# A change to a kernel

A Trainium2 kernel in raw Bass. Each change is traced through the code before it is run; then its result is given, and at the end why.

## The inputs

From the reference program:

~~~python
kernel_name = 'mk_xattn_ffn_d1_seqx_r8_46d296'
~~~

The reference program's inputs, by name, type and shape:

~~~text
x: float32 [4, 256, 128]
ctx_1024: float32 [4, 1601, 128]
L0_xattn_Wq: float32 [128, 128]
L0_xattn_bq: float32 [128]
L0_xattn_Wk: float32 [128, 128]
L0_xattn_bk: float32 [128]
L0_xattn_Wv: float32 [128, 128]
L0_xattn_bv: float32 [128]
L0_ffn_router_weight: float32 [8, 128]
L0_ffn_router_bias: float32 [8]
L0_ffn_gate_up_proj: float32 [8, 128, 512]
L0_ffn_gate_up_bias: float32 [8, 512]
L0_ffn_down_proj: float32 [8, 256, 128]
L0_ffn_down_bias: float32 [8, 128]
~~~

## The kernel

This version passes the check below. Parts that the changes do not touch are left out, as marked.

~~~python
import numpy as np
import concourse.bass as bass
from concourse import mybir
from contextlib import ExitStack
F32 = mybir.dt.float32
F32R = mybir.dt.float32r
ALU = mybir.AluOpType
ACT = mybir.ActivationFunctionType
AX = mybir.AxisListType
BATCHES, QUERIES, DIM = 4, 256, 128
KEYS = 1601
EXPERTS, HIDDEN, TOP_K = 8, 256, 2
P = 128
TILES = BATCHES * QUERIES // P
TPB = QUERIES // P
KT_FULL = KEYS // P
KT = KT_FULL + 1
K_REST = KEYS - KT_FULL * P
KEYS_EVEN = KEYS + KEYS % 2
# ... lines 20 to 25 left out
SCORE_CHUNKS = [(c * _CW, _CW, _CW) for c in range(3)] + [(3 * _CW, KEYS - 3 * _CW, KEYS_EVEN - 3 * _CW)]
NCH = len(SCORE_CHUNKS)
PREP = [(0, 2), (2, 3), (5, 3)]
CTX_GROUPS = [(t, min(4, KT - t)) for t in range(0, KT, 4)]
PT_GROUPS = [(t, min(2, KT - t)) for t in range(0, KT, 2)]
PAIRS = EXPERTS // 2
HALF = TILES // 2
HTOK = HALF * P
STEPS = 2 * EXPERTS
# ... lines 35 to 53 stand in the diff
            return es.enter_context(nc.sbuf_tensor(name, shape, dt))
        def sem(name):
# ... lines 56 to 71 stand in the diff
        ident = sb("ident", [P, P])
        before = sb("before", [P, EXPERTS, EXPERTS])
        minus_half = sb("minus_half", [P, TILES])
        e_base = sb("e_base", [P, HALF * EXPERTS])
# ... lines 76 to 81 left out
        mv2 = sb("mv2", [P, TILES, 2])
        ve2 = sb("ve2", [P, TILES])
        rstd2 = sb("rstd2", [P, TILES])
        xn2 = sb("xn2", [P, TILES, DIM])
        xT = sb("xT", [P, TILES * P])
        qT = sb("qT", [P, TILES * P])
# ... lines 88 to 99 left out
        oT = sb("oT", [P, TPB * P])
        xb = sb("xb", [P, TILES, DIM])
        x1 = sb("x1", [P, TILES, DIM])
        x2_hi = sb("x2_hi", [P, TILES * P], F32R)
        x2_lo = sb("x2_lo", [P, TILES * P], F32R)
        wr_hi = sb("wr_hi", [P, EXPERTS], F32R)
        wr_lo = sb("wr_lo", [P, EXPERTS], F32R)
        logit = sb("logit", [P, TILES, EXPERTS])
        lmax = sb("lmax", [P, TILES])
        ex = sb("ex", [P, TILES, EXPERTS])
# ... lines 110 to 115 left out
        w_scaled = sb("w_scaled", [P, TILES * EXPERTS])
# ... lines 117 to 121 left out
        act_t = [old[:].rearrange("p (c t) -> p c t", c=2) for old in (xT, qT)]
        y_sb = xn2[:].rearrange("p (k t) d -> p k (t d)", k=2)
        out_sb = xn
        S = [es.enter_context(nc.psum_tensor(f"S{i}", [P, 512], F32)) for i in range(4)]
        T = [es.enter_context(nc.psum_tensor(f"T{i}", [P, 512], F32)) for i in range(2)]
# ... lines 127 to 135 stand in the diff
        var2_ready, rstd2_ready, xn2_ready = sem("var2_ready"), sem("rstd2_ready"), sem("xn2_ready")
        xT_done, xT_copied, q_done, q_copied = sem("xT_done"), sem("xT_copied"), sem("q_done"), sem("q_copied")
        g_done, g_hi_ready, g_lo_ready, clip_ready = sem("g_done"), sem("g_hi_ready"), sem("g_lo_ready"), sem("clip_ready")
        t_done, t_free = [sem("t_done0"), sem("t_done1")], [sem("t_free0"), sem("t_free1")]
        ct_hi_ready = sem("ct_hi_ready")
        s_done, s_free = sem("s_done"), sem("s_free")
        negmax_ready, clipped, p_ready = sem("negmax_ready"), sem("clipped"), sem("p_ready")
        o_done, oT_copied, v_done, x1_ready = sem("o_done"), sem("oT_copied"), sem("v_done"), sem("x1_ready")
        xb_ready, inv_ready = sem("xb_ready"), sem("inv_ready")
        x2_done, x2_hi_ready, x2_lo_ready = sem("x2_done"), sem("x2_hi_ready"), sem("x2_lo_ready")
        r_done, logit_ready, ldiff_ready, exp_ready = sem("r_done"), sem("logit_ready"), sem("ldiff_ready"), sem("exp_ready")
        route_ready = sem("route_ready")
        chain = sem("chain")
        w_ready = sem("w_ready")
        w_hi_ready = sem("w_hi_ready")
        gub1_ready = sem("gub1_ready")
# ... lines 152 to 157 stand in the diff
        out_v = out.rearrange("b (t p) d -> p (b t) d", p=P)
        SETUP_CONSTS = 6
# ... lines 160 to 177 stand in the diff
            nc.gpsimd.memset(minus_half[:], -0.5).then_inc(const_ready, 1)
            pool.wait_ge(const_ready, 2)
            nc.gpsimd.affine_select(out=ident[:], in_=ident[:], compare_op=ALU.not_equal, fill=1.0, base=0,
                                    pattern=[[-1, P]], channel_multiplier=1).then_inc(const_ready, 1)
            def inverse_root(dst, src, n, ready, k, then):
                pool.wait_ge(ready, k)
                nc.gpsimd.tensor_tensor(dst, src, minus_half[:, 0:n], ALU.pow).then_inc(then, 1)
            inverse_root(rstd[:, 0:TPB], ve[:, 0:TPB], TPB, var_ready, 1, rstd_ready)
            inverse_root(rstd[:, TPB:TILES], ve[:, TPB:TILES], TILES - TPB, var_ready, 2, rstd_ready)
            nc.gpsimd.memset(e_base[:], E_BASE).then_inc(const_ready, 1)
            nc.gpsimd.memset(before[:], 1.0).then_inc(const_ready, 1)
# ... lines 189 to 196 stand in the diff
                inverse_root(rstd2[:, s], ve2[:, s], TPB, var2_ready, b + 1, rstd2_ready)
            pool.wait_ge(ldiff_ready, 2)
            nc.gpsimd.tensor_tensor(ex[:, HALF:TILES, :], e_base[:].rearrange("p (t e) -> p t e", e=EXPERTS),
                                    logit[:, HALF:TILES, :], ALU.pow).then_inc(exp_ready, 1)
            def add_expert(step, k):
                _, h = PAIR_STEPS[k]
                pool.wait_ge(y_scaled, step + 1)
                acc = x1[:, h * HALF:(h + 1) * HALF, :].rearrange("p t d -> p (t d)")
                if not isinstance(step, int) or step >= 1:
                    pool.wait_ge(y_added, step)
# ... lines 207 to 226 stand in the diff
                t0, n = PREP[j]
                act.wait_ge(q_done, j + 1)
                act.wait_ge(bq_scaled, 1)
                nc.scalar.activation(qT[:, t0 * P:(t0 + n) * P], M[:, 0:n * P], ACT.Identity, bias=bqs_sb[:],
                                     scale=SCALE).then_inc(q_copied, 1)
            def copy_xT(j):
                t0, n = PREP[j]
                act.wait_ge(xT_done, j + 1)
                nc.scalar.activation(xT[:, t0 * P:(t0 + n) * P], M[:, 0:n * P], ACT.Copy).then_inc(xT_copied, 1)
            def split_g(j):
                t0, n = PREP[j]
                act.wait_ge(g_done, j + 1)
                nc.scalar.activation(g_hi[:, t0 * P:(t0 + n) * P], M[:, 0:n * P], ACT.Copy).then_inc(g_hi_ready, 1)
            def split_ctx(b, g):
                t0, n = CTX_GROUPS[g]
                bank, before_it = T_USE["ctx", b, g]
# ... lines 243 to 251 left out
            def copy_pT(b, g):
                t0, n = PT_GROUPS[g]
                bank, before_it = T_USE["pt", b, g]
                rows = P if t0 < KT_FULL else K_REST
                act.wait_ge(t_done[bank], before_it + 1)
                nc.scalar.activation(pT[0:rows, t0:t0 + n, :].rearrange("p t q -> p (t q)"), T[bank][0:rows, 0:n * TPB * P],
                                     ACT.Copy).then_inc(t_free[bank], 1)
            def copy_oT(b):
                act.wait_ge(o_done, b + 1)
                nc.scalar.activation(oT[:], O[:, 0:TPB * P], ACT.Copy).then_inc(oT_copied, 1)
            def split_x2(b):
                act.wait_ge(x2_done, b + 1)
                nc.scalar.activation(x2_hi[:, b * QUERIES:(b + 1) * QUERIES], M[:, 0:QUERIES], ACT.Copy).then_inc(x2_hi_ready, 1)
            copy_xT(0)
            split_ctx(0, 0)
            split_ctx(0, 1)
            evict_q(0)
            split_ctx(0, 2)
# ... lines 270 to 281 stand in the diff
                    split_ctx(b + 1, 2)
# ... lines 283 to 309 stand in the diff
                    if not isinstance(step, int) or step >= 2:
                        act.wait_ge(act_ready, step * 2 - 2)
                    nc.scalar.activation(up[:, k % 2, ih, :], S[2 * ih + 1][:], ACT.Identity,
                                         bias=gub1_sb[:, bass.ds(col + 2 + ih, 1)]).then_inc(up_copied, 1)
                    act.wait_ge(gate_copied, step * 2 + ih + 1)
                    nc.scalar.activation(gate[:, k % 2, ih, :], gate[:, k % 2, ih, :], ACT.Silu,
                                         scale=ALPHA).then_inc(silu_ready, 1)
            def scale_y(step, k, e):
                _, h = PAIR_STEPS[k]
                act.wait_ge(y_done, step + 1)
                if not isinstance(step, int) or step >= 2:
                    act.wait_ge(y_added, step - 1)
                for t in range(HALF):
                    n = h * HALF + t
# ... lines 324 to 331 stand in the diff
                e, h = PAIR_STEPS[k]
                act.wait_ge(route_ready, h + 1)
                scale_y(k, k, e)
                s = k + 2
                expert(s, s % 4, (s // 4 * 2 + PAIR_STEPS[s % 4][0]) * 4)
            with act.Fori(1, PAIRS - 1) as i:
                for k in range(4):
                    scale_y(i * 4 + k, k, i * 2 + PAIR_STEPS[k][0])
                    s = k + 2
# ... lines 341 to 347 stand in the diff
                if k == 0:
                    for h, bank in enumerate((O, M)):
                        act.wait_ge(wT_done, h + 1)
                        nc.scalar.activation(wT[:, h * HTOK:(h + 1) * HTOK], bank[0:EXPERTS, :], ACT.Copy).then_inc(wT_copied, 1)
        @block.vector
        def _(dve):
            links = [0]
            def link(ins):
                links[0] += 1
                ins.then_inc(chain, 1)
                dve.wait_ge(chain, links[0])
            def moments(src, st, m, v, t0, n, then):
                for t in range(t0, t0 + n):
                    ins = nc.vector.bn_stats(st[:, t, :], src[:, t, :])
# ... lines 362 to 366 left out
            def normalise(dst, src, m, r, t0, n, ready, k, then):
                dve.wait_ge(ready, k)
                for t in range(t0, t0 + n):
                    ins = nc.vector.tensor_scalar(dst[:, t, :], src[:, t, :], m[:, t, 0:1], r[:, t:t + 1],
                                                  ALU.subtract, ALU.mult)
                ins.then_inc(then, 1)
            def split_g(j):
                t0, n = PREP[j]
                s = slice(t0 * P, (t0 + n) * P)
                dve.wait_ge(g_hi_ready, j + 1)
                nc.vector.tensor_tensor(g_lo[:, s], M[:, 0:n * P], g_hi[:, s].bitcast(F32), ALU.subtract)
                nc.vector.tensor_scalar(clip_hi[:, t0:t0 + n], M[:, 3 * P:3 * P + n], -1.0, CLIP, ALU.mult, ALU.add)
                nc.vector.tensor_scalar(row_max[:, t0:t0 + n, NCH], M[:, 3 * P:3 * P + n], -1.0, -CLIP,
                                        ALU.mult, ALU.add).then_inc(g_lo_ready, 1)
            def split_ctx(b, g):
                t0, n = CTX_GROUPS[g]
                bank, _ = T_USE["ctx", b, g]
                w = min(n * P, KEYS - t0 * P)
                s = slice(t0 * P, t0 * P + w)
# ... lines 386 to 392 stand in the diff
                    if b >= 1:
                        dve.wait_ge(p_ready, n - TPB + 1)
                for c in chunks:
                    c0, w, _ = SCORE_CHUNKS[c]
                    dve.wait_ge(s_done, n * NCH + c + 1)
# ... lines 398 to 403 stand in the diff
                                            ALU.max).then_inc(clipped, 1)
            def residual(b):
                s = slice(b * TPB, (b + 1) * TPB)
                dve.wait_ge(p_ready, (b + 1) * TPB)
                link(nc.vector.reciprocal(inv_sum[:, s], row_sum[:, s]))
                dve.wait_ge(v_done, b + 1)
                dve.wait_ge(xb_ready, 1)
                for q in range(TPB):
                    n = b * TPB + q
# ... lines 413 to 418 stand in the diff
                s = slice(b * QUERIES, (b + 1) * QUERIES)
                dve.wait_ge(x2_hi_ready, b + 1)
                nc.vector.tensor_tensor(x2_lo[:, s], M[:, 0:QUERIES], x2_hi[:, s].bitcast(F32),
                                        ALU.subtract).then_inc(x2_lo_ready, 1)
# ... lines 423 to 431 stand in the diff
                dve.wait_ge(logit_ready, (h + 1) * HALF // TPB)
                link(nc.vector.tensor_reduce(lmax[:, s], logit[:, s, :], AX.X, ALU.max))
                nc.vector.tensor_tensor(logit[:, s, :], logit[:, s, :], lmax[:, s].unsqueeze(2).to_broadcast(over),
                                        ALU.subtract).then_inc(ldiff_ready, 1)
            def route(h):
                s = slice(h * HALF, (h + 1) * HALF)
                dve.wait_ge(exp_ready, h + 1)
# ... lines 439 to 455 left out
            def split_w(e, buf):
# ... lines 457 to 459 left out
                nc.vector.tensor_tensor(w_lo[buf][:], src, w_hi[buf][:].bitcast(F32), ALU.subtract).then_inc(w_ready, 1)
            def prep_of(n):
                return next(j for j, (t0, m) in enumerate(PREP) if t0 <= n < t0 + m)
            for i in range(2):
                nc.vector.memset(ct_hi[i][:, KEYS:KEYS_EVEN].bitcast(F32), 0.0)
                ins = nc.vector.memset(ct_lo[i][:, KEYS:KEYS_EVEN].bitcast(F32), 0.0)
            nc.vector.memset(inv_sum[:, 0:1], 0.0).then_inc(pad_ready, 1)
# ... lines 467 to 473 stand in the diff
            split_ctx(0, 0)
            split_ctx(0, 1)
            normalise(xn, x_sb, mv, rstd, *PREP[1], rstd_ready, 2, xn_ready)
            split_ctx(0, 2)
# ... lines 478 to 519 stand in the diff
                    nc.vector.tensor_scalar(gate[:, k % 2, ih, :], S[2 * ih][:], gub_sb[:, bass.ds(col + ih, 1)], LIMIT,
                                            ALU.add, ALU.min).then_inc(gate_copied, 1)
                    dve.wait_ge(up_copied, step * 2 + ih + 1)
                    nc.vector.tensor_scalar(up[:, k % 2, ih, :], up[:, k % 2, ih, :], 1.0 + LIMIT, 1.0 - LIMIT,
                                            ALU.min, ALU.max).then_inc(up_clipped, 1)
                if split is not None:
                    dve.wait_ge(gu_done, step * 4 + 4)
                    split_w(split, k % 2)
                for ih in range(2):
                    dve.wait_ge(up_clipped, step * 2 + ih + 1)
                    dve.wait_ge(silu_ready, step * 2 + ih + 1)
                    if not isinstance(step, int) or step >= 2:
# ... lines 532 to 538 stand in the diff
            add_router_bias(last)
            route_differences(1)
            expert(2, 2, 0, split=2)
            route(1)
            expert(3, 3, 4, split=3)
            with dve.Fori(1, PAIRS - 1) as i:
                for k in range(4):
                    e, h = PAIR_STEPS[k]
                    expert(i * 4 + k, k, i * 8 + e * 4, split=i * 2 + 2 + e if h == 1 else None)
            i = PAIRS - 1
            for k in range(4):
# ... lines 550 to 559 stand in the diff
                nc.tensor.matmul(dst, a_hi, b_hi, start=True, stop=False)
                nc.tensor.matmul(dst, a_hi, b_lo, start=False, stop=False)
                return nc.tensor.matmul(dst, a_lo, b_hi, start=False, stop=True)
            def transpose_xn(j):
# ... lines 564 to 569 left out
                for t in range(n):
                    ins = nc.tensor.transpose(M[:, t * P:(t + 1) * P], xn[:, t0 + t, :], ident[:])
# ... lines 572 to 584 stand in the diff
                ins.then_inc(g_done, 1)
            def transpose_ctx(b, g):
                t0, n = CTX_GROUPS[g]
                bank, before_it = T_USE["ctx", b, g]
                pe.wait_ge(ctx_in_s[b], 32)
                if before_it:
                    pe.wait_ge(t_free[bank], before_it)
                for t in range(t0, t0 + n):
                    rows = P if t < KT_FULL else K_REST
                    ins = nc.tensor.transpose(T[bank][:, (t - t0) * P:(t - t0) * P + rows], ctx_sb[b][0:rows, t, :],
                                              ident[0:rows, 0:rows])
                ins.then_inc(t_done[bank], 1)
            def scores(b, q, chunks):
# ... lines 598 to 612 left out
            def transpose_p(b, g):
                t0, n = PT_GROUPS[g]
                bank, before_it = T_USE["pt", b, g]
                pe.wait_ge(p_ready, (b + 1) * TPB)
                pe.wait_ge(t_free[bank], before_it)
                for t in range(t0, t0 + n):
                    rows = P if t < KT_FULL else K_REST
                    for q in range(TPB):
                        at = ((t - t0) * TPB + q) * P
                        ins = nc.tensor.transpose(T[bank][0:rows, at:at + P], pr[:, b % 2, q, t * P:t * P + rows], ident[:])
                ins.then_inc(t_done[bank], 1)
            def weighted_sum(b, g):
                t0, n = PT_GROUPS[g]
                bank, before_it = T_USE["pt", b, g]
                pe.wait_ge(t_free[bank], before_it + 1)
                if g == 0 and b:
                    pe.wait_ge(x1_ready, b)
                for t in range(t0, t0 + n):
                    rows = P if t < KT_FULL else K_REST
                    ins = nc.tensor.matmul(O[:, 0:TPB * P], ctx_sb[b][0:rows, t, :], pT[0:rows, t, :],
                                           start=(t == 0), stop=(t == KT - 1))
# ... lines 634 to 643 stand in the diff
                if b:
                    pe.wait_ge(logit_ready, b)
                for q in range(TPB):
                    ins = nc.tensor.transpose(M[:, q * P:(q + 1) * P], xn2[:, b * TPB + q, :], ident[:])
                ins.then_inc(x2_done, 1)
            def router(b):
                pe.wait_ge(x2_lo_ready, b + 1)
                for q in range(TPB):
                    tok = slice((b * TPB + q) * P, (b * TPB + q + 1) * P)
                    ins = three(M[:, q * EXPERTS:(q + 1) * EXPERTS], x2_hi[:, tok], x2_lo[:, tok], wr_hi[:], wr_lo[:])
                ins.then_inc(r_done, 1)
            transpose_xn(0)
            transpose_ctx(0, 0)
            transpose_ctx(0, 1)
            project_q(0)
# ... lines 659 to 706 stand in the diff
                buf = k % 2
                if ih == 0:
                    pe.wait_ge(w_ready, loads)
                for part in range(2):
                    if isinstance(step, int) and step == 0:
                        if ih == 0 and part == 0:
                            pe.wait_ge(s_free, TILES * NCH)
                    else:
# ... lines 715 to 721 stand in the diff
                    pe.wait_ge(y_scaled, step - 1)
                for t in range(HALF):
# ... lines 724 to 742 stand in the diff
            with pe.Fori(1, PAIRS - 1) as i:
                for k in range(4):
                    down(i * 4 + k, k, i * 2 + PAIR_STEPS[k][0])
                    s = k + 2
                    for ih in range(2):
# ... lines 748 to 754 stand in the diff
                        gate_up(i * 4 + s, s, ih, i * 2 + PAIR_STEPS[s][0] + 1)
                if k == 0:
                    pe.wait_ge(logit_ready, BATCHES)
                    pe.wait_ge(route_ready, 2)
                    for h, bank in enumerate((O, M)):
                        for t in range(HALF):
# ... lines 761 to 767 stand in the diff
                            n = h * HALF + t
                            ins = nc.tensor.matmul(bank[:, t * DIM:(t + 1) * DIM], wT[:, n * P:(n + 1) * P], db_sb[:],
                                                   start=True, stop=True)
                        ins.then_inc(db_done, 1)
def kernel(x, ctx_1024, L0_xattn_Wq, L0_xattn_bq, L0_xattn_Wk, L0_xattn_bk, L0_xattn_Wv, L0_xattn_bv,
           L0_ffn_router_weight, L0_ffn_router_bias, L0_ffn_gate_up_proj, L0_ffn_gate_up_bias,
           L0_ffn_down_proj, L0_ffn_down_bias):
    import concourse.bacc as bacc
# ... lines 776 to 788 stand in the diff
    out = nc.dram_tensor("out_x", (BATCHES, QUERIES, DIM), F32, kind="ExternalOutput").ap()
    build(nc, *args, out)
    r = run_bass_kernel_spmd(nc, [arrays], core_ids=[0])
    return r.results[0]["out_x"]
~~~

## The check

Each version is built for the chip and then run in the instruction-level simulator with its race detector on. The run must end, and the outputs must be finite and agree with the reference within bounds. A version can fail by a data race, a semaphore race, a deadlock, NaN or inf, wrong values, a read of memory that it has not written, or a refusal by the build. The simulator fills memory that was never written with NaN and refuses most reads of bytes that still belong to an earlier tile. The race detector takes semaphore waits and drains, with what follows from them, as order. Queue order serves between TensorE's matmuls and transposes, except in the row-tile case below; on another engine it does not order a compute instruction's write after an earlier compute instruction's read, whatever the distance. It also counts as data races, when nothing orders them, two engines on one PSUM bank and 32-partition quadrant, reads included; two matmuls from different row tiles of one tiling mode into one bank and quadrant; and two Pool instructions in which different Q7 cores both read or both write the same 16 partitions, the cores being counted from each operand's start partition. A wait on an engine's compute instruction covers its earlier compute instructions. Most reads of SBUF or PSUM bytes last written under another tensor's name are refused, padding included.

## Change 1, to the kernel above

~~~diff
--- before.py
+++ after.py
@@ -35,19 +35,17 @@
 PAIR_STEPS = [(0, 0), (1, 0), (0, 1), (1, 1)]
 def _transpose_bank_uses():
     order = [("ctx", 0, g) for g in range(len(CTX_GROUPS))]
-    for b in range(BATCHES):
-        if b + 1 < BATCHES:
-            order += [("ctx", b + 1, g) for g in range(len(CTX_GROUPS))]
-        if b >= 1:
-            order += [("pt", b - 1, g) for g in range(len(PT_GROUPS))]
-    order += [("pt", BATCHES - 1, g) for g in range(len(PT_GROUPS))]
+    for b in range(BATCHES + 1):
+        for ctx_part, pt_part in (((0, 1), (0, 1, 2, 3)), ((2, 3), (4, 5, 6))):
+            order += [("ctx", b + 1, g) for g in ctx_part if b + 1 < BATCHES]
+            order += [("pt", b - 1, g) for g in pt_part if b >= 1]
     seen, found = [0, 0], {}
     for kind, b, g in order:
         found[kind, b, g] = (g % 2, seen[g % 2])
         seen[g % 2] += 1
     return found, seen
 T_USE, T_TOTAL = _transpose_bank_uses()
-def build(nc, x, ctx_in, wq, wkT, bqk, wv, bv, wrT, rb, gu, gub, dn, db, out):
+def build(nc, x, ctx_in, att_w, more_w, rows, gu, dn, db, out):
     es = ExitStack()
     with es:
         def sb(name, shape, dt=F32):
@@ -56,16 +54,14 @@
             return es.enter_context(nc.semaphore(name))
         x_sb = sb("x_sb", [P, TILES, DIM])
         ctx_sb = [sb(f"ctx_sb{b}", [P, KT, DIM]) for b in range(BATCHES)]
-        wq_sb = sb("wq_sb", [P, DIM])
-        wkT_sb = sb("wkT_sb", [P, DIM])
-        bqk_sb = sb("bqk_sb", [P, 2])
-        wv_sb = sb("wv_sb", [P, DIM])
+        att_sb = sb("att_sb", [P, 2 * DIM + 2])
+        wq_sb, wkT_sb, bqk_sb = att_sb[:, 0:DIM], att_sb[:, DIM:2 * DIM], att_sb[:, 2 * DIM:2 * DIM + 2]
+        more_sb = sb("more_sb", [P, DIM + EXPERTS + EXPERTS * 4])
+        wv_sb, wr_sb, gub_sb = more_sb[:, 0:DIM], more_sb[:, DIM:DIM + EXPERTS], more_sb[:, DIM + EXPERTS:]
+        rows_sb = sb("rows_sb", [P, DIM + EXPERTS])
+        bv_sb, rb_sb = rows_sb[:, 0:DIM], rows_sb[:, DIM:DIM + EXPERTS]
         bqs_sb = sb("bqs_sb", [P, 1])
-        bv_sb = sb("bv_sb", [P, DIM])
-        wr_sb = sb("wr_sb", [P, EXPERTS])
-        rb_sb = sb("rb_sb", [P, EXPERTS])
         gu_sb = sb("gu_sb", [P, EXPERTS * 2 * HIDDEN])
-        gub_sb = sb("gub_sb", [P, EXPERTS * 4])
         gub1_sb = sb("gub1_sb", [P, EXPERTS * 4])
         dn_sb = sb("dn_sb", [P, EXPERTS * 2 * DIM])
         db_sb = sb("db_sb", [EXPERTS, DIM])
@@ -127,9 +123,9 @@
         O = es.enter_context(nc.psum_tensor("O", [P, 512], F32))
         M = es.enter_context(nc.psum_tensor("M", [P, 512], F32))
         bq_scaled = sem("bq_scaled")
-        x0_in, x1_in, qk_in, route_in = sem("x0_in"), sem("x1_in"), sem("qk_in"), sem("route_in")
+        x0_in, x1_in, att_in, more_in = sem("x0_in"), sem("x1_in"), sem("att_in"), sem("more_in")
         ctx_in_s = [sem(f"ctx_in{b}") for b in range(BATCHES)]
-        v_in, gu_in, dn_in, out_done = sem("v_in"), sem("gu_in"), sem("dn_in"), sem("out_done")
+        rows_in, db_in, gu_in, dn_in, out_done = sem("rows_in"), sem("db_in"), sem("gu_in"), sem("dn_in"), sem("out_done")
         const_ready = sem("const_ready")
         pad_ready = sem("pad_ready")
         var_ready, rstd_ready, xn_ready = sem("var_ready"), sem("rstd_ready"), sem("xn_ready")
@@ -152,6 +148,7 @@
         gu_done, gate_copied, up_copied = sem("gu_done"), sem("gate_copied"), sem("up_copied")
         silu_ready, up_clipped, act_ready = sem("silu_ready"), sem("up_clipped"), sem("act_ready")
         y_done, y_scaled, y_added = sem("y_done"), sem("y_scaled"), sem("y_added")
+        bias_added, y_tile_done = sem("bias_added"), sem("y_tile_done")
         wT_done, wT_copied, db_done, out_ready = sem("wT_done"), sem("wT_copied"), sem("db_done"), sem("out_ready")
         block = es.enter_context(nc.Block())
         x_v = x.rearrange("b (t p) d -> p (b t) d", p=P)
@@ -160,18 +157,24 @@
         @block.sync
         def _(sp):
             sp.dma_start(x_sb[:, 0:TPB], x_v[:, 0:TPB]).then_inc(x0_in, 16)
-            sp.dma_start(x_sb[:, TPB:TILES], x_v[:, TPB:TILES]).then_inc(x1_in, 16)
             for b in range(BATCHES):
                 sp.dma_start(ctx_sb[b][:, 0:KT_FULL, :],
                              ctx_in[b, 0:KT_FULL * P, :].rearrange("(p t) d -> p t d", t=KT_FULL)).then_inc(ctx_in_s[b], 16)
                 sp.dma_start(ctx_sb[b][0:K_REST, KT_FULL, :], ctx_in[b, KT_FULL * P:KEYS, :]).then_inc(ctx_in_s[b], 16)
+                if b == 0:
+                    sp.dma_start(x_sb[:, TPB:TILES], x_v[:, TPB:TILES]).then_inc(x1_in, 16)
+                    sp.dma_start(rows_sb[:], rows.partition_broadcast(P)).then_inc(rows_in, 16)
+                    sp.dma_start(more_sb[:], more_w).then_inc(more_in, 16)
             sp.dma_start(gu_sb[:].rearrange("p (e n) -> p e n", e=EXPERTS), gu.rearrange("e h n -> h e n")).then_inc(gu_in, 16)
             sp.dma_start(dn_sb[:].rearrange("p (e c h) -> p e c h", e=EXPERTS, c=2),
                          dn.rearrange("e (c p) h -> p e c h", p=P)).then_inc(dn_in, 16)
-            for h in range(2):
-                sp.wait_ge(out_ready, h + 1)
-                sp.dma_start(out_v[:, h * HALF:(h + 1) * HALF], out_sb[:, h * HALF:(h + 1) * HALF]).then_inc(out_done, 16)
-            sp.wait_ge(out_done, 32)
+            sp.dma_start(db_sb[:], db).then_inc(db_in, 16)
+            sp.wait_ge(out_ready, 1)
+            sp.dma_start(out_v[:, 0:HALF], out_sb[:, 0:HALF]).then_inc(out_done, 16)
+            for t in range(HALF, TILES, 2):
+                sp.wait_ge(out_ready, t - HALF + 3)
+                sp.dma_start(out_v[:, t:t + 2], out_sb[:, t:t + 2]).then_inc(out_done, 16)
+            sp.wait_ge(out_done, 48)
         @block.gpsimd
         def _(pool):
             nc.gpsimd.memset(ident[:], 0.0).then_inc(const_ready, 1)
@@ -189,8 +192,8 @@
             pool.wait_ge(const_ready, 5)
             nc.gpsimd.affine_select(out=before[:], in_=before[:], compare_op=ALU.is_gt, fill=0.0, base=0,
                                     pattern=[[1, EXPERTS], [-1, EXPERTS]], channel_multiplier=0).then_inc(const_ready, 1)
-            pool.wait_ge(v_in, 32)
-            nc.gpsimd.tensor_tensor(xb[:], x_sb[:], bv_sb[:].unsqueeze(1).to_broadcast([P, TILES, DIM]),
+            pool.wait_ge(rows_in, 16)
+            nc.gpsimd.tensor_tensor(xb[:], x_sb[:], bv_sb.unsqueeze(1).to_broadcast([P, TILES, DIM]),
                                     ALU.add).then_inc(xb_ready, 1)
             for b in range(BATCHES):
                 s = slice(b * TPB, (b + 1) * TPB)
@@ -207,20 +210,14 @@
                 nc.gpsimd.tensor_tensor(acc, acc, y_sb[:, k % 2, :], ALU.add).then_inc(y_added, 1)
             for k in range(4):
                 add_expert(k, k)
-            with pool.Fori(1, PAIRS) as i:
+            with pool.Fori(1, PAIRS - 1) as i:
                 for k in range(4):
                     add_expert(i * 4 + k, k)
+            for k in range(3):
+                add_expert((PAIRS - 1) * 4 + k, k)
         @block.scalar
         def _(act):
-            act.dma_start(wq_sb[:], wq).then_inc(qk_in, 16)
-            act.dma_start(wkT_sb[:], wkT).then_inc(qk_in, 16)
-            act.dma_start(bqk_sb[:], bqk).then_inc(qk_in, 16)
-            act.dma_start(wv_sb[:], wv).then_inc(v_in, 16)
-            act.dma_start(bv_sb[:], bv.partition_broadcast(P)).then_inc(v_in, 16)
-            act.dma_start(wr_sb[:], wrT).then_inc(route_in, 16)
-            act.dma_start(rb_sb[:], rb.partition_broadcast(P)).then_inc(route_in, 16)
-            act.dma_start(gub_sb[:], gub).then_inc(route_in, 16)
-            act.dma_start(db_sb[:], db).then_inc(route_in, 16)
+            act.dma_start(att_sb[:], att_w).then_inc(att_in, 16)
             act.wait_ge(pad_ready, 1)
             nc.scalar.activation(neg_max[:, 0:1], inv_sum[:, 0:1], ACT.Exp)
             def evict_q(j):
@@ -270,12 +267,17 @@
             split_ctx(0, 3)
             split_g(0)
             for b in range(BATCHES):
-                if b + 1 < len(PREP):
-                    copy_xT(b + 1)
                 if b + 1 < BATCHES:
                     split_ctx(b + 1, 0)
                     split_ctx(b + 1, 1)
+                if b + 1 < len(PREP):
+                    copy_xT(b + 1)
+                if b >= 1:
+                    for g in range(3):
+                        copy_pT(b - 1, g)
                 exponentials(b, 0)
+                if b >= 1:
+                    copy_pT(b - 1, 3)
                 if b + 1 < len(PREP):
                     evict_q(b + 1)
                 if b + 1 < BATCHES:
@@ -283,27 +285,17 @@
                     split_ctx(b + 1, 3)
                 if b + 1 < len(PREP):
                     split_g(b + 1)
+                if b >= 2:
+                    split_x2(b - 2)
                 if b >= 1:
-                    copy_pT(b - 1, 0)
-                    copy_pT(b - 1, 1)
+                    for g in range(4, len(PT_GROUPS)):
+                        copy_pT(b - 1, g)
                 exponentials(b, 1)
                 if b >= 1:
-                    copy_pT(b - 1, 2)
-                    copy_pT(b - 1, 3)
-                    if b >= 2:
-                        split_x2(b - 2)
-                    for g in range(4, len(PT_GROUPS)):
-                        copy_pT(b - 1, g)
                     copy_oT(b - 1)
             last = BATCHES - 1
-            for g in range(len(PT_GROUPS)):
-                copy_pT(last, g)
-                if g == 2:
-                    act.wait_ge(ldiff_ready, 1)
-                    nc.scalar.activation(ex[:, 0:HALF, :], logit[:, 0:HALF, :], ACT.Exp).then_inc(exp_ready, 1)
-                if g == 5:
-                    split_x2(last - 1)
-            copy_oT(last)
+            act.wait_ge(ldiff_ready, 1)
+            nc.scalar.activation(ex[:, 0:HALF, :], logit[:, 0:HALF, :], ACT.Exp).then_inc(exp_ready, 1)
             def expert(step, k, col):
                 for ih in range(2):
                     act.wait_ge(gu_done, step * 4 + 2 * ih + 2)
@@ -324,8 +316,14 @@
                     ins = nc.scalar.activation(y_sb[:, k % 2, t * DIM:(t + 1) * DIM], T[k % 2][:, t * DIM:(t + 1) * DIM],
                                                ACT.Copy, scale=w_scaled[:, bass.ds(e * TILES + n, 1)])
                 ins.then_inc(y_scaled, 1)
+            for g in range(3):
+                copy_pT(last, g)
             act.wait_ge(gub1_ready, 1)
             expert(0, 0, 0)
+            for g in range(3, len(PT_GROUPS)):
+                copy_pT(last, g)
+            split_x2(last - 1)
+            copy_oT(last)
             split_x2(last)
             expert(1, 1, 4)
             for k in range(4):
@@ -341,7 +339,8 @@
                     expert(i * 4 + s, s % 4, i * 8 + (s // 4 * 2 + PAIR_STEPS[s % 4][0]) * 4)
             i = PAIRS - 1
             for k in range(4):
-                scale_y(i * 4 + k, k, i * 2 + PAIR_STEPS[k][0])
+                if k < 3:
+                    scale_y(i * 4 + k, k, i * 2 + PAIR_STEPS[k][0])
                 s = k + 2
                 if s < 4:
                     expert(i * 4 + s, s, (i * 2 + PAIR_STEPS[s][0]) * 4)
@@ -386,7 +385,7 @@
                 dve.wait_ge(ct_hi_ready, b * len(CTX_GROUPS) + g + 1)
                 nc.vector.tensor_tensor(ct_lo[b % 2][:, s], T[bank][:, 0:w], ct_hi[b % 2][:, s].bitcast(F32),
                                         ALU.subtract).then_inc(t_free[bank], 1)
-            def clip_scores(b, q, chunks):
+            def clip_scores(b, q, chunks, between):
                 n = b * TPB + q
                 if chunks[0] == 0:
                     dve.wait_ge(g_lo_ready, prep_of(n) + 1)
@@ -398,6 +397,7 @@
                     nc.vector.tensor_scalar(sc[:, q, c0:c0 + w], S[c][:, 0:w], clip_hi[:, n:n + 1], None, ALU.min, ALU.max,
                                             accum_out=row_max[:, n, c:c + 1]).then_inc(s_free, 1)
                 if chunks[-1] == NCH - 1:
+                    between()
                     dve.wait_ge(s_free, (n + 1) * NCH)
                     nc.vector.tensor_reduce(neg_max[:, n:n + 1], row_max[:, n, :], AX.X, ALU.max, negate=True).then_inc(negmax_ready, 1)
                     nc.vector.tensor_scalar(sc[:, q, 0:KEYS], sc[:, q, 0:KEYS], row_max[:, n, NCH:NCH + 1], None,
@@ -413,6 +413,7 @@
                     ins = nc.vector.scalar_tensor_tensor(x1[:, n, :], O[:, q * DIM:(q + 1) * DIM], inv_sum[:, n:n + 1],
                                                          xb[:, n, :], ALU.mult, ALU.add)
                 ins.then_inc(x1_ready, 1)
+            def residual_moments(b):
                 dve.wait_ge(x1_ready, b + 1)
                 moments(x1, stats2, mv2, ve2, b * TPB, TPB, var2_ready)
             def split_x2(b):
@@ -423,9 +424,9 @@
             def add_router_bias(b):
                 s = slice(b * TPB, (b + 1) * TPB)
                 dve.wait_ge(r_done, b + 1)
-                dve.wait_ge(route_in, 64)
+                dve.wait_ge(rows_in, 16)
                 nc.vector.tensor_tensor(logit[:, s, :], M[:, 0:TPB * EXPERTS].rearrange("p (t e) -> p t e", e=EXPERTS),
-                                        rb_sb[:].unsqueeze(1).to_broadcast([P, TPB, EXPERTS]), ALU.add).then_inc(logit_ready, 1)
+                                        rb_sb.unsqueeze(1).to_broadcast([P, TPB, EXPERTS]), ALU.add).then_inc(logit_ready, 1)
             over = [P, HALF, EXPERTS]
             def route_differences(h):
                 s = slice(h * HALF, (h + 1) * HALF)
@@ -467,7 +468,7 @@
             dve.wait_ge(x0_in, 16)
             moments(x_sb, stats, mv, ve, 0, TPB, var_ready)
             normalise(xn, x_sb, mv, rstd, 0, TPB, rstd_ready, 1, xn_ready)
-            dve.wait_ge(qk_in, 48)
+            dve.wait_ge(att_in, 16)
             nc.vector.tensor_scalar(bqs_sb[:], bqk_sb[:, 0:1], SCALE, None, ALU.mult).then_inc(bq_scaled, 1)
             dve.wait_ge(x1_in, 16)
             moments(x_sb, stats, mv, ve, TPB, TILES - TPB, var_ready)
@@ -478,42 +479,41 @@
             split_ctx(0, 3)
             split_g(0)
             for b in range(BATCHES):
-                clip_scores(b, 0, range(NCH))
                 if b + 1 < BATCHES:
                     split_ctx(b + 1, 0)
                     split_ctx(b + 1, 1)
+                def after_first():
+                    if b >= 2:
+                        residual(b - 2)
+                def after_second():
+                    if b + 1 < len(PREP):
+                        split_g(b + 1)
+                    if b >= 2:
+                        split_x2(b - 2)
+                clip_scores(b, 0, range(NCH), after_first)
                 if b >= 2:
-                    residual(b - 2)
-                clip_scores(b, 1, range(NCH))
-                if b >= 2:
-                    normalise(xn2, x1, mv2, rstd2, (b - 2) * TPB, TPB, rstd2_ready, b - 1, xn2_ready)
+                    residual_moments(b - 2)
                 if b + 1 < BATCHES:
                     split_ctx(b + 1, 2)
                     split_ctx(b + 1, 3)
-                if b + 1 < len(PREP):
-                    split_g(b + 1)
+                if b >= 2:
+                    normalise(xn2, x1, mv2, rstd2, (b - 2) * TPB, TPB, rstd2_ready, b - 1, xn2_ready)
+                clip_scores(b, 1, range(NCH), after_second)
                 if b == 0:
                     normalise(xn, x_sb, mv, rstd, *PREP[2], rstd_ready, 2, xn_ready)
-                    dve.wait_ge(route_in, 64)
-                    nc.vector.tensor_scalar(gub1_sb[:], gub_sb[:], 1.0, None, ALU.add).then_inc(gub1_ready, 1)
-                    link(nc.vector.tensor_copy(wr_hi[:], wr_sb[:]))
-                    nc.vector.tensor_tensor(wr_lo[:], wr_sb[:], wr_hi[:].bitcast(F32), ALU.subtract)
+                    dve.wait_ge(more_in, 16)
+                    nc.vector.tensor_scalar(gub1_sb[:], gub_sb, 1.0, None, ALU.add).then_inc(gub1_ready, 1)
+                    link(nc.vector.tensor_copy(wr_hi[:], wr_sb))
+                    nc.vector.tensor_tensor(wr_lo[:], wr_sb, wr_hi[:].bitcast(F32), ALU.subtract)
                 if b == 1:
                     dve.wait_ge(gu_in, 16)
                     split_w(0, 0)
                     split_w(1, 1)
                 if b >= 2:
-                    split_x2(b - 2)
                     add_router_bias(b - 2)
                 if b == BATCHES - 1:
                     route_differences(0)
             last = BATCHES - 1
-            residual(last - 1)
-            normalise(xn2, x1, mv2, rstd2, (last - 1) * TPB, TPB, rstd2_ready, last, xn2_ready)
-            split_x2(last - 1)
-            add_router_bias(last - 1)
-            route(0)
-            residual(last)
             def expert(step, k, col, split=None):
                 for ih in range(2):
                     dve.wait_ge(gu_done, step * 4 + 2 * ih + 1)
@@ -532,7 +532,15 @@
                         dve.wait_ge(y_done, step - 1)
                     nc.vector.tensor_tensor(act_t[k % 2][:, ih, :], up[:, k % 2, ih, :], gate[:, k % 2, ih, :],
                                             ALU.mult).then_inc(act_ready, 1)
+            residual(last - 1)
+            residual_moments(last - 1)
             expert(0, 0, 0)
+            normalise(xn2, x1, mv2, rstd2, (last - 1) * TPB, TPB, rstd2_ready, last, xn2_ready)
+            route(0)
+            split_x2(last - 1)
+            add_router_bias(last - 1)
+            residual(last)
+            residual_moments(last)
             normalise(xn2, x1, mv2, rstd2, last * TPB, TPB, rstd2_ready, BATCHES, xn2_ready)
             split_x2(last)
             expert(1, 1, 4)
@@ -550,10 +558,18 @@
                 expert(i * 4 + k, k, i * 8 + PAIR_STEPS[k][0] * 4)
             for h, bank in enumerate((O, M)):
                 dve.wait_ge(db_done, h + 1)
-                dve.wait_ge(y_added, STEPS - 2 + 2 * h)
+                dve.wait_ge(y_added, STEPS - 2 + h)
                 s = slice(h * HALF, (h + 1) * HALF)
-                nc.vector.tensor_tensor(out_sb[:, s, :], bank[:].rearrange("p (t d) -> p t d", d=DIM), x1[:, s, :],
-                                        ALU.add).then_inc(out_ready, 1)
+                dst = out_sb if h == 0 else x1
+                nc.vector.tensor_tensor(dst[:, s, :], bank[:].rearrange("p (t d) -> p t d", d=DIM), x1[:, s, :],
+                                        ALU.add).then_inc(out_ready if h == 0 else bias_added, 1)
+            dve.wait_ge(bias_added, 1)
+            for t in range(HALF):
+                n = HALF + t
+                dve.wait_ge(y_tile_done, t + 1)
+                w = (EXPERTS - 1) * TILES + n
+                nc.vector.scalar_tensor_tensor(out_sb[:, n, :], S[t][:, 0:DIM], w_scaled[:, w:w + 1],
+                                               x1[:, n, :], ALU.mult, ALU.add).then_inc(out_ready, 1)
         @block.tensor
         def _(pe):
             def three(dst, a_hi, a_lo, b_hi, b_lo):
@@ -572,13 +588,13 @@
                 ins.then_inc(xT_done, 1)
             def project_q(j):
                 t0, n = PREP[j]
-                pe.wait_ge(qk_in, 48)
+                pe.wait_ge(att_in, 16)
                 pe.wait_ge(xT_copied, j + 1)
-                nc.tensor.matmul(M[:, 0:n * P], wq_sb[:], xT[:, t0 * P:(t0 + n) * P], start=True, stop=True).then_inc(q_done, 1)
+                nc.tensor.matmul(M[:, 0:n * P], wq_sb, xT[:, t0 * P:(t0 + n) * P], start=True, stop=True).then_inc(q_done, 1)
             def fold_keys(j):
                 t0, n = PREP[j]
                 pe.wait_ge(q_copied, j + 1)
-                nc.tensor.matmul(M[:, 0:n * P], wkT_sb[:], qT[:, t0 * P:(t0 + n) * P], start=True, stop=True)
+                nc.tensor.matmul(M[:, 0:n * P], wkT_sb, qT[:, t0 * P:(t0 + n) * P], start=True, stop=True)
                 for t in range(n):
                     ins = nc.tensor.matmul(M[:, 3 * P + t:3 * P + t + 1], qT[:, (t0 + t) * P:(t0 + t + 1) * P],
                                            bqk_sb[:, 1:2], start=True, stop=True)
@@ -634,10 +650,10 @@
                 if t == KT - 1:
                     ins.then_inc(o_done, 1)
             def project_v(b):
-                pe.wait_ge(v_in, 32)
+                pe.wait_ge(more_in, 16)
                 pe.wait_ge(oT_copied, b + 1)
                 for q in range(TPB):
-                    ins = nc.tensor.matmul(O[:, q * DIM:(q + 1) * DIM], oT[:, q * P:(q + 1) * P], wv_sb[:], start=True, stop=True)
+                    ins = nc.tensor.matmul(O[:, q * DIM:(q + 1) * DIM], oT[:, q * P:(q + 1) * P], wv_sb, start=True, stop=True)
                 ins.then_inc(v_done, 1)
             def transpose_x2(b):
                 pe.wait_ge(xn2_ready, b + 1)
@@ -659,48 +675,43 @@
             transpose_ctx(0, 2)
             transpose_ctx(0, 3)
             fold_keys(0)
+            def sum_part(b, part):
+                if part == 0:
+                    transpose_p(b, 0)
+                    transpose_p(b, 1)
+                for g in range(3) if part == 0 else range(3, len(PT_GROUPS)):
+                    if part == 1 and g + 1 < len(PT_GROUPS):
+                        transpose_p(b, g + 1)
+                    weighted_sum(b, g)
+                    if part == 0 and g < 2:
+                        transpose_p(b, g + 2)
             for b in range(BATCHES):
+                if b + 1 < BATCHES:
+                    transpose_ctx(b + 1, 0)
+                    transpose_ctx(b + 1, 1)
                 scores(b, 0, range(0, 2))
                 if b >= 2:
                     project_v(b - 2)
                 scores(b, 0, range(2, NCH))
                 if b + 1 < len(PREP):
                     transpose_xn(b + 1)
-                if b + 1 < BATCHES:
-                    transpose_ctx(b + 1, 0)
-                    transpose_ctx(b + 1, 1)
-                scores(b, 1, range(0, 2))
+                if b >= 1:
+                    sum_part(b - 1, 0)
                 if b + 1 < len(PREP):
                     project_q(b + 1)
-                scores(b, 1, range(2, NCH))
                 if b + 1 < BATCHES:
                     transpose_ctx(b + 1, 2)
                     transpose_ctx(b + 1, 3)
+                scores(b, 1, range(NCH))
                 if b + 1 < len(PREP):
                     fold_keys(b + 1)
+                if b >= 2:
+                    transpose_x2(b - 2)
                 if b >= 1:
-                    transpose_p(b - 1, 0)
-                    transpose_p(b - 1, 1)
-                    for g in range(len(PT_GROUPS)):
-                        weighted_sum(b - 1, g)
-                        if g + 2 < len(PT_GROUPS):
-                            transpose_p(b - 1, g + 2)
-                        if b >= 2 and g == 1:
-                            transpose_x2(b - 2)
-                        if b >= 2 and g == 4:
-                            router(b - 2)
+                    sum_part(b - 1, 1)
+                if b >= 2:
+                    router(b - 2)
             last = BATCHES - 1
-            project_v(last - 1)
-            transpose_p(last, 0)
-            transpose_p(last, 1)
-            for g in range(len(PT_GROUPS)):
-                weighted_sum(last, g)
-                if g + 2 < len(PT_GROUPS):
-                    transpose_p(last, g + 2)
-                if g == 3:
-                    transpose_x2(last - 1)
-                if g == 5:
-                    router(last - 1)
             def gate_up(step, k, ih, loads):
                 _, h = PAIR_STEPS[k]
                 tok = slice(h * HTOK, (h + 1) * HTOK)
@@ -715,7 +726,7 @@
                         pe.wait_ge(up_copied if part else gate_copied, step * 2 + ih - 1)
                     col = slice((part * 2 + ih) * P, (part * 2 + ih + 1) * P)
                     three(S[2 * ih + part][:], w_hi[buf][:, col], w_lo[buf][:, col], x2_hi[:, tok], x2_lo[:, tok]).then_inc(gu_done, 1)
-            def down(step, k, e):
+            def down(step, k, e, tiles_apart=False):
                 if isinstance(step, int) and step < 2:
                     pe.wait_ge(t_free[k % 2], T_TOTAL[k % 2])
                 else:
@@ -724,19 +735,29 @@
                     for ih in range(2):
                         if t == 0:
                             pe.wait_ge(act_ready, step * 2 + ih + 1)
-                        ins = nc.tensor.matmul(T[k % 2][:, t * DIM:(t + 1) * DIM], act_t[k % 2][:, ih, t * P:(t + 1) * P],
+                        dst = S[t][:, 0:DIM] if tiles_apart else T[k % 2][:, t * DIM:(t + 1) * DIM]
+                        ins = nc.tensor.matmul(dst, act_t[k % 2][:, ih, t * P:(t + 1) * P],
                                                dn_sb[:, bass.ds((e * 2 + ih) * DIM, DIM)], start=(ih == 0), stop=(ih == 1))
-                ins.then_inc(y_done, 1)
+                    if tiles_apart:
+                        ins.then_inc(y_tile_done, 1)
+                if not tiles_apart:
+                    ins.then_inc(y_done, 1)
             gate_up(0, 0, 0, 1)
+            gate_up(0, 0, 1, 1)
+            project_v(last - 1)
+            sum_part(last, 0)
+            sum_part(last, 1)
+            transpose_x2(last - 1)
+            gate_up(1, 1, 0, 2)
             project_v(last)
-            gate_up(0, 0, 1, 1)
-            gate_up(1, 1, 0, 2)
+            router(last - 1)
             gate_up(1, 1, 1, 2)
-            transpose_x2(last)
-            router(last)
             pe.wait_ge(dn_in, 16)
             for k in range(4):
                 down(k, k, PAIR_STEPS[k][0])
+                if k == 0:
+                    transpose_x2(last)
+                    router(last)
                 s = k + 2
                 for ih in range(2):
                     gate_up(s, s % 4, ih, s // 4 * 2 + PAIR_STEPS[s % 4][0] + 1)
@@ -748,7 +769,7 @@
                         gate_up(i * 4 + s, s % 4, ih, i * 2 + s // 4 * 2 + PAIR_STEPS[s % 4][0] + 1)
             i = PAIRS - 1
             for k in range(4):
-                down(i * 4 + k, k, i * 2 + PAIR_STEPS[k][0])
+                down(i * 4 + k, k, i * 2 + PAIR_STEPS[k][0], tiles_apart=(k == 3))
                 s = k + 2
                 if s < 4:
                     for ih in range(2):
@@ -761,7 +782,7 @@
                             ins = nc.tensor.transpose(bank[0:EXPERTS, t * P:(t + 1) * P], w_route[:, h * HALF + t, :], ident[:])
                         ins.then_inc(wT_done, 1)
                 if k == 1:
-                    pe.wait_ge(route_in, 64)
+                    pe.wait_ge(db_in, 16)
                     for h, bank in enumerate((O, M)):
                         pe.wait_ge(wT_copied, h + 1)
                         for t in range(HALF):
@@ -776,13 +797,13 @@
     from concourse.bass_utils import run_bass_kernel_spmd
     a = np.ascontiguousarray
     arrays = {
-        "in_x": a(x), "in_ctx": a(ctx_1024), "in_wq": a(L0_xattn_Wq), "in_wkT": a(np.asarray(L0_xattn_Wk).T),
-        "in_bqk": a(np.stack([np.asarray(L0_xattn_bq), np.asarray(L0_xattn_bk)], axis=1)),
-        "in_wv": a(L0_xattn_Wv), "in_bv": a(L0_xattn_bv),
-        "in_wrT": a(np.asarray(L0_ffn_router_weight).T), "in_rb": a(L0_ffn_router_bias),
-        "in_gu": a(L0_ffn_gate_up_proj),
-        "in_gub": a(np.asarray(L0_ffn_gate_up_bias).reshape(EXPERTS * 4, P).T),
-        "in_dn": a(L0_ffn_down_proj), "in_db": a(L0_ffn_down_bias),
+        "in_x": a(x), "in_ctx": a(ctx_1024),
+        "in_att_w": a(np.concatenate([L0_xattn_Wq, np.asarray(L0_xattn_Wk).T, np.asarray(L0_xattn_bq)[:, None],
+                                      np.asarray(L0_xattn_bk)[:, None]], axis=1)),
+        "in_more_w": a(np.concatenate([L0_xattn_Wv, np.asarray(L0_ffn_router_weight).T,
+                                       np.asarray(L0_ffn_gate_up_bias).reshape(EXPERTS * 4, P).T], axis=1)),
+        "in_rows": a(np.concatenate([L0_xattn_bv, L0_ffn_router_bias])),
+        "in_gu": a(L0_ffn_gate_up_proj), "in_dn": a(L0_ffn_down_proj), "in_db": a(L0_ffn_down_bias),
     }
     nc = bacc.Bacc("TRN2", target_bir_lowering=False, num_devices=1)
     args = [nc.dram_tensor(n, v.shape, mybir.dt.from_np(v.dtype), kind="ExternalInput").ap() for n, v in arrays.items()]
~~~

### Trace

1. Hunks in order:
- `T_USE` gets a new order for banks T0/T1.
- Weights are packed into `att_sb` [128,258], `more_sb` [128,168] and `rows_sb` [128,136].
- New semaphores: `att_in`, `more_in`, `rows_in`, `db_in`, `bias_added`, `y_tile_done`.
- SP: loads regrouped, three stores, `out_done` 48.
- Pool: `xb` waits `rows_in`; adds steps 0..14 only.
- ACT: one load; loop and tail reordered; `scale_y(15)` dropped.
- DVE: `between()` hook, `residual_moments` split off, reordering, a final per-tile read of `S[t]`.
- PE: new load waits, `sum_part`, reordering, `down(15)` into `S[0..3]`.
- Host: concatenated arrays.

2. Packing. Columns 0:128 are Wq, 128:256 WkT, 256 bq, 257 bk. `more_w` is 128+8+32 = 168 and `rows` 128+8 = 136, matching the slices. All are fp32 column slices, so offsets are element-aligned. Each new load semaphore has one DMA and is waited at 16.
- `att_in`: `project_q`, and DVE before `bqs_sb`.
- `more_in`: `project_v`, and DVE at b=0, ahead of the reads of `wr_sb` and `gub_sb`.
- `rows_in`: Pool and `add_router_bias`.
- `db_in`: PE at k=1.
Does Pool read the delayed `x_sb[:, 2:8]` early? It has waited `var_ready` 2, which follows DVE's `wait_ge(x1_in, 16)`.

3. Does PE use T in `T_USE` order? At b=0 the list gives ctx1 0,1,2,3, as PE issues. At b=1 it gives ctx2 0,1; pt0 0..3; ctx2 2,3; pt0 4..6. PE issues `transpose_ctx(2,0)`, `(2,1)`, then tp0, tp1, ws0, tp2, ws1, tp3, ws2, then ctx 2,3, then tp4, ws3, tp5, ws4, tp6, ws5, ws6. At b=3 ctx drops out; list trip 4 is pt3 0..6, PE's tail. Each transpose waits `t_free[bank] >= before_it`, so only one release per bank is outstanding, and ACT's and DVE's increments cannot stand in for each other.

4. Is there a cycle in the loop? Trip b=1:
- ACT `copy_xT(2)` needs `transpose_xn(2)`, behind `transpose_ctx(2,0)`, `transpose_ctx(2,1)` and `scores(1,0)`.
- tp0 needs `p_ready` 2, from trip 0.
- `transpose_ctx(2,3)` needs `copy_pT(0,3)`, behind `exponentials(1,0)`, which depends on DVE's `clip_scores(1,0)`; that needs nothing later on PE.
- DVE's `after_second` needs `g_hi_ready` 3, from `fold_keys(2)`, which follows `scores(1,1)`; the four chunk clips precede `between()`.
Trips b=2, 3: `residual(b-2)` needs `v_done` b-1, and `project_v(b-2)` needs `copy_oT(b-2)` from the previous trip. ws0 waits `x1_ready` b-1 from that residual. `transpose_x2(b-2)` needs `normalise`, which precedes `clip_scores(b,1)`. At b=2 tp4 needs DVE's `split_ctx(b+1,2)`, also earlier; at b=3, where ctx drops out, it needs ACT's `copy_pT(2,2)`, ahead of `exponentials(3,0)`. Every wait points backward. The waits inside `scores`, `transpose_xn` and `exponentials` are left out.

5. Reused SBUF in the loop.
- `ct_lo[(b+1)%2]` is now written before `scores(b,0)`. Its last reader is `scores(b-1,1)`, earlier on PE than `transpose_ctx(b+1,0)`, whose `t_done` covers it; `ct_hi_ready` carries that to DVE.
- `scores(b,0)` needs ctx b groups 2,3. At b=0,1,2 the two transposes just issued waited `t_free` past them; at b=3, tp4 and tp5 of trip 2 did.
- `pT` group g: tp(b,g) follows ws(b-1,g) on PE, so `t_done` orders the overwrite.
- `pr[b%2]`: ACT has copied all of pt(b-2) in the previous trip.
- The hooked `split_g(b+1)` writes `row_max` for tiles 2..4 (b=0) and 5..7 (b=1), while tiles 1 and 3 are being clipped; the tiles are disjoint.

6. Banks M and O. The Trainium skill, "PSUM — Partial Sum Buffer", states that two engines on one bank and quadrant collide, reads included. `transpose_x2(0)` waits `xn2_ready` 1, which comes after DVE's `split_g(2)`, which waited ACT's read. `router` waits `x2_lo_ready`; the next `transpose_x2` waits `logit_ready`. On O the chain runs `o_done`, `oT_copied`, `v_done`, `x1_ready`, one engine at a time.

7. Tail, following PE.
- `gate_up(0,0,0/1)`: `s_free` 32 frees S; tokens 0:512 were covered by `router(1)`'s `x2_lo_ready` 2.
- `project_v(2)` lets DVE run `residual(2)`, giving `x1_ready` 3 for ws0.
- ws3 needs `copy_pT(3,3)`, behind ACT's `expert(0)`, which needs `gate_copied` 1,2 from DVE's `expert(0)`; that needs `gu_done` ≤ 4 and ACT's own `up_copied` and `silu_ready`.
- `transpose_x2(2)`: `xn2_ready` 3, `logit_ready` 2, both available.
- `project_v(3)`: `oT_copied` 4 follows ACT's `split_x2(2)`, whose transpose is already issued.
- `router(2)`: DVE's `split_x2(2)` sits after `route(0)`, whose `exp_ready` 1 comes at the start of ACT's tail. Pool's increment needs `ldiff_ready` 2, issued after `route(0)`, so value 1 has one source.
- `down(0)`: `T_TOTAL` and `act_ready` 1,2 are reached.
- `transpose_x2(3)`: `xn2_ready` 4, `logit_ready` 3. ACT's and DVE's `split_x2(3)` then precede their `expert(1)`, which gives `gate_copied` 3 for `gate_up(2)`.
The tail runs through.

8. Aliases in the tail. `y_sb` views `xn2`: k=0 is tiles 0..3, k=1 tiles 4..7. Could `scale_y` overwrite what the delayed `transpose_x2(3)` reads (tiles 6,7)? `scale_y(0)` touches tiles 0..3 only. `scale_y(1)` waits `y_done` 2 from `down(1)`, issued after that transpose. `act_t[0]` views `xT`, last read by `project_q(2)`, covered by `gu_done`. Pool's first add into `x1[4:8]` (step 2) follows `route_ready` 2, after `normalise(last)`. The declarations of `gate` and `up` are left out.

9. Counts after removing step 15. `y_done`, `y_scaled` and `y_added` each end at 15. Highest waits: DVE `y_done` 14, ACT `y_done` 15, PE `y_scaled` 14, Pool `y_scaled` 15, ACT `y_added` 13. The last h=0 add is step 13, count 14 = `STEPS - 2`. The last h=1 add is step 14, count 15 = `STEPS - 1`. The waits removed with `scale_y(15)` and `add_expert(15)` guarded T1, `y_sb` and the add, none of which step 15 now performs there.

10. `down(15)` into S. Can the first write of `S[0]` meet a reader of step 15? It waits `act_ready` 31. DVE issues that multiply after both gate copies and after waiting `up_copied` 31 and 32, so ACT's reads of S1 and S3 are complete too. Each tile has `start` at ih=0 in its own bank. DVE reads `S[t]` after `y_tile_done` t+1 while PE writes `S[t+1]`, another bank.

11. Final sum. Step 15 has e = 3·2+1 = 7, h=1, so `w = 7*TILES + n` equals the dropped `e * TILES + n`. `w_scaled` is ordered through `db_done`, which follows PE's `route_ready` 2. The in-place `x1[4:8]` write precedes its read by `wait_ge(bias_added, 1)`. `out_ready` counts 1, then 2..5 for tiles 4..7; SP waits 3 for tiles 4,5 and 5 for tiles 6,7. Three stores give 48, waited in full.

12. No printed line yields a cycle, an unordered access or a wrong index. The riskiest new access is `down(15)` writing `S[0..3]`, closed by `pe.wait_ge(act_ready, step * 2 + ih + 1)`; next is the late read of `xn2` tiles 6,7, closed by `act.wait_ge(y_done, step + 1)`. The version should pass, with the remaining doubt in the omitted waits.

Verdict before the run: it passes the check (chance of passing: 85 in 100).

### Result

The version passed the check.

## Why change 1 passed

A near version failed with a data race:

~~~text
PsumBankConflict: PSUM bank conflict (core 0): DVE READ(T1) and the earlier PE WRITE(T1) both use PSUM bank 5, partitions 0-31, and nothing orders them: the earlier instruction is PE instruction #702 and engine DVE is only synchronized with PE instructions through #696.
Prior Instruction I-2419 :  PE Matmult out=[dt.float32@T1_set+384:[[512, 128], [1, 128]]] in=[dt.float32@dn_sb_set+1920:[[2048, 128], [1, 128]], dt.float32@qT_set+896:[[1024, 128], [1, 128]]] start_tensor_calc=False stop_tensor_calc=True tile_size=(128, 128) tile_position=(0, 0)  update:S[y_tile_done]++1
[cut]
~~~

From that version to this one:

~~~diff
--- before.py
+++ after.py
@@ -569,5 +569,5 @@
                 dve.wait_ge(y_tile_done, t + 1)
                 w = (EXPERTS - 1) * TILES + n
-                nc.vector.scalar_tensor_tensor(out_sb[:, n, :], T[1][:, t * DIM:(t + 1) * DIM], w_scaled[:, w:w + 1],
+                nc.vector.scalar_tensor_tensor(out_sb[:, n, :], S[t][:, 0:DIM], w_scaled[:, w:w + 1],
                                                x1[:, n, :], ALU.mult, ALU.add).then_inc(out_ready, 1)
         @block.tensor
@@ -736,5 +736,6 @@
                         if t == 0:
                             pe.wait_ge(act_ready, step * 2 + ih + 1)
-                        ins = nc.tensor.matmul(T[k % 2][:, t * DIM:(t + 1) * DIM], act_t[k % 2][:, ih, t * P:(t + 1) * P],
+                        dst = S[t][:, 0:DIM] if tiles_apart else T[k % 2][:, t * DIM:(t + 1) * DIM]
+                        ins = nc.tensor.matmul(dst, act_t[k % 2][:, ih, t * P:(t + 1) * P],
                                                dn_sb[:, bass.ds((e * 2 + ih) * DIM, DIM)], start=(ih == 0), stop=(ih == 1))
                     if tiles_apart:
~~~

The most exposed place is the last expert step, where DVE reads each finished tile while TensorE is still writing the next. `y_tile_done` is raised after each tile's second matmul, so `dve.wait_ge(y_tile_done, t + 1)` covers tiles 0..t only. What keeps this safe is `dst = S[t][:, 0:DIM] if tiles_apart else ...` with the matching read of `S[t][:, 0:DIM]`: four tiles, four banks.

The near version kept all four tiles in `T[1]`. The message names DVE READ(T1) against PE WRITE(T1), bank 5, partitions 0-31. The write is I-2419 at `T1_set+384`, tile 3 (3·128), with `dn_sb_set+1920` = (7·2+1)·128. DVE was synchronized through #696 only, six instructions short of #702, so the read is likely that of tile 0. The columns are disjoint, but the rule, in the message and in the Trainium skill, "PSUM — Partial Sum Buffer", goes by bank and quadrant; the skill reports a collision error and wrong read data on trn2.

The other steps also write `T[k % 2]`, but `scale_y` waits `y_done`, raised after the last tile. Reuse of S is ordered by `pe.wait_ge(act_ready, step * 2 + ih + 1)`: value 31 follows both gate copies and DVE's wait on `up_copied` 32.

The trace in hindsight. The forecast was right. Step 10 decided it: "DVE reads `S[t]` after `y_tile_done` t+1 while PE writes `S[t+1]`, another bank", the property the near version lacked, and `act_ready` 31 for the first write into S. Step 12 ranked that access first. Steps 4, 5 and 8 rested partly on left-out lines: the waits in `scores`, `transpose_xn` and `exponentials`, the readers of `ct_lo`, the declarations of `gate` and `up`. The run settles those doubts for the simulator; no chip run of this version is shown.

To carry over. When one completion signal after a group of matmuls is split into one signal per tile, check that each tile's PSUM output has its own bank, since the reader of an early tile overlaps later writes and disjoint columns of one bank and quadrant still collide.
